# Sliding 16-row-chunk X and Y buffers, a three-slot OUT ring, an interleaved second and first row pass, and a split row-matrix build in the two-layer cross-conv kernel

A Trainium2 kernel in raw Bass, reviewed for correctness before it was run.

## The reference

~~~python
import numpy as np
import jax
import jax.numpy as jnp
def _softmax(x, axis=-1):
    return jax.nn.softmax(x, axis=axis)
def _gelu(x):
    return jax.nn.gelu(x, approximate=True)
def _silu(x):
    return jax.nn.silu(x)
def _sigmoid(x):
    return jax.nn.sigmoid(x)
def _layernorm(x, axis=-1, eps=1e-05):
    m = jnp.mean(x, axis=axis, keepdims=True)
    v = jnp.var(x, axis=axis, keepdims=True)
    return (x - m) / jnp.sqrt(v + eps)
def _scatter_add(tgt, idx, src, axis=0):
    return tgt.at[idx].add(src)
def _segment_sum(src, seg, n):
    return jax.ops.segment_sum(src, seg, n)
kernel_name = 'mk_conv_seq_d2_conv_nchw16_r2_a29974'
def setup_inputs(seed: int=0):
    np.random.seed(seed)
    _w = jnp.asarray
    def _rec_inputs():
        import jax
        import jax.numpy as jnp
        _gk = jax.random.key(seed)
        x = -7.109e-05 + 0.9999 * jax.random.normal(jax.random.fold_in(_gk, 1), (1, 16, 1024, 1024), jnp.float32)
        return x
    x = _rec_inputs()
    def _L0_conv_setup():
        import jax, jax.numpy as jnp
        import numpy as np
        B, H, T, S = (1, 16, 1024, 1024)
        G, I = (1, 2)
        M = H // G
        key = jax.random.key(seed)
        ks = jax.random.split(key, 8)
        scale = 0.02
        return {'inputs': jax.random.normal(ks[0], (B, H, T, S), dtype=jnp.float32), 'w': jax.random.normal(ks[1], (G, M, M), dtype=jnp.float32) * scale, 'qw1': jax.random.normal(ks[2], (B, T, G, I, M), dtype=jnp.float32) * scale, 'qw2': jax.random.normal(ks[3], (B, T, G, I, M), dtype=jnp.float32) * scale, 'kw1': jax.random.normal(ks[4], (B, S, G, I, M), dtype=jnp.float32) * scale, 'kw2': jax.random.normal(ks[5], (B, S, G, I, M), dtype=jnp.float32) * scale, 'qdd': jax.random.normal(ks[6], (B, T, G, M), dtype=jnp.float32) * scale, 'kdd': jax.random.normal(ks[7], (B, S, G, M), dtype=jnp.float32) * scale}
    _L0_conv_all = _L0_conv_setup()
    _L0_conv_in = {k: v for k, v in _L0_conv_all.items() if k in ('w', 'qw1', 'qw2', 'kw1', 'kw2', 'qdd', 'kdd')}
    del _L0_conv_all
    def _L1_conv_setup():
        import jax, jax.numpy as jnp
        import numpy as np
        B, H, T, S = (1, 16, 1024, 1024)
        G, I = (1, 2)
        M = H // G
        key = jax.random.key(seed)
        ks = jax.random.split(key, 8)
        scale = 0.02
        return {'inputs': jax.random.normal(ks[0], (B, H, T, S), dtype=jnp.float32), 'w': jax.random.normal(ks[1], (G, M, M), dtype=jnp.float32) * scale, 'qw1': jax.random.normal(ks[2], (B, T, G, I, M), dtype=jnp.float32) * scale, 'qw2': jax.random.normal(ks[3], (B, T, G, I, M), dtype=jnp.float32) * scale, 'kw1': jax.random.normal(ks[4], (B, S, G, I, M), dtype=jnp.float32) * scale, 'kw2': jax.random.normal(ks[5], (B, S, G, I, M), dtype=jnp.float32) * scale, 'qdd': jax.random.normal(ks[6], (B, T, G, M), dtype=jnp.float32) * scale, 'kdd': jax.random.normal(ks[7], (B, S, G, M), dtype=jnp.float32) * scale}
    _L1_conv_all = _L1_conv_setup()
    _L1_conv_in = {k: v for k, v in _L1_conv_all.items() if k in ('w', 'qw1', 'qw2', 'kw1', 'kw2', 'qdd', 'kdd')}
    del _L1_conv_all
    return {'x': x, 'L0_conv_w': _L0_conv_in['w'], 'L0_conv_qw1': _L0_conv_in['qw1'], 'L0_conv_qw2': _L0_conv_in['qw2'], 'L0_conv_kw1': _L0_conv_in['kw1'], 'L0_conv_kw2': _L0_conv_in['kw2'], 'L0_conv_qdd': _L0_conv_in['qdd'], 'L0_conv_kdd': _L0_conv_in['kdd'], 'L1_conv_w': _L1_conv_in['w'], 'L1_conv_qw1': _L1_conv_in['qw1'], 'L1_conv_qw2': _L1_conv_in['qw2'], 'L1_conv_kw1': _L1_conv_in['kw1'], 'L1_conv_kw2': _L1_conv_in['kw2'], 'L1_conv_qdd': _L1_conv_in['qdd'], 'L1_conv_kdd': _L1_conv_in['kdd']}
def reference(x, L0_conv_w, L0_conv_qw1, L0_conv_qw2, L0_conv_kw1, L0_conv_kw2, L0_conv_qdd, L0_conv_kdd, L1_conv_w, L1_conv_qw1, L1_conv_qw2, L1_conv_kw1, L1_conv_kw2, L1_conv_qdd, L1_conv_kdd):
    import jax
    import jax.numpy as jnp
    def _L0_conv_ref(inputs, w, qw1, qw2, kw1, kw2, qdd, kdd):
        import jax, jax.numpy as jnp
        import numpy as np
        B, H, T, S = (1, 16, 1024, 1024)
        G, I = (1, 2)
        M = H // G
        b, h, t, s = inputs.shape
        x = inputs.reshape(b, G, h // G, t, s)
        wI = w + jnp.eye(w.shape[-1], dtype=w.dtype)
        ret = jnp.einsum('BGMTS,GMN->BGNTS', x, wI)
        hq = jnp.einsum('BGMTS,BTGIM->BGITS', x, qw1)
        ret = ret + jnp.einsum('BGITS,BTGIM->BGMTS', hq, qw2)
        hk = jnp.einsum('BGMTS,BSGIM->BGITS', x, kw1)
        ret = ret + jnp.einsum('BGITS,BSGIM->BGMTS', hk, kw2)
        ret = ret + x * qdd.transpose(0, 2, 3, 1)[:, :, :, :, None]
        ret = ret + x * kdd.transpose(0, 2, 3, 1)[:, :, :, None, :]
        return ret.reshape(b, h, t, s)
    def _L1_conv_ref(inputs, w, qw1, qw2, kw1, kw2, qdd, kdd):
        import jax, jax.numpy as jnp
        import numpy as np
        B, H, T, S = (1, 16, 1024, 1024)
        G, I = (1, 2)
        M = H // G
        b, h, t, s = inputs.shape
        x = inputs.reshape(b, G, h // G, t, s)
        wI = w + jnp.eye(w.shape[-1], dtype=w.dtype)
        ret = jnp.einsum('BGMTS,GMN->BGNTS', x, wI)
        hq = jnp.einsum('BGMTS,BTGIM->BGITS', x, qw1)
        ret = ret + jnp.einsum('BGITS,BTGIM->BGMTS', hq, qw2)
        hk = jnp.einsum('BGMTS,BSGIM->BGITS', x, kw1)
        ret = ret + jnp.einsum('BGITS,BSGIM->BGMTS', hk, kw2)
        ret = ret + x * qdd.transpose(0, 2, 3, 1)[:, :, :, :, None]
        ret = ret + x * kdd.transpose(0, 2, 3, 1)[:, :, :, None, :]
        return ret.reshape(b, h, t, s)
    def _gn(v, G=8, eps=1e-05):
        B_, C_, H_, W_ = v.shape
        g = v.reshape(B_, G, C_ // G, H_, W_)
        m = jnp.mean(g, axis=(2, 3, 4), keepdims=True)
        s = jnp.var(g, axis=(2, 3, 4), keepdims=True)
        return ((g - m) / jnp.sqrt(s + eps)).reshape(v.shape)
    def _ln_c(v, eps=1e-06):
        m = jnp.mean(v, axis=1, keepdims=True)
        s = jnp.var(v, axis=1, keepdims=True)
        return (v - m) / jnp.sqrt(s + eps)
    def _ln_t(v, eps=1e-05):
        m = jnp.mean(v, axis=-1, keepdims=True)
        s = jnp.var(v, axis=-1, keepdims=True)
        return (v - m) / jnp.sqrt(s + eps)
    def _to_tokens(v):
        B_, C_, H_, W_ = v.shape
        return v.reshape(B_, C_, H_ * W_).transpose(0, 2, 1)
    def _from_tokens(t, like):
        B_, C_, H_, W_ = like.shape
        return t.transpose(0, 2, 1).reshape(B_, C_, H_, W_)
    x = _L0_conv_ref(x, L0_conv_w, L0_conv_qw1, L0_conv_qw2, L0_conv_kw1, L0_conv_kw2, L0_conv_qdd, L0_conv_kdd)
    x = _L1_conv_ref(x, L1_conv_w, L1_conv_qw1, L1_conv_qw2, L1_conv_kw1, L1_conv_kw2, L1_conv_qdd, L1_conv_kdd)
    return x
_drawn_inputs = setup_inputs
def setup_inputs(seed=0):
    import zlib
    import numpy as np
    out = dict(_drawn_inputs(seed))
    spreads = {}
    factors = {'L0_conv_qw1': 8.0,
     'L0_conv_qw2': 8.0,
     'L0_conv_kw1': 8.0,
     'L0_conv_kw2': 8.0,
     'L0_conv_qdd': 2.851,
     'L0_conv_kdd': 2.847,
     'L1_conv_qw1': 8.0,
     'L1_conv_qw2': 8.0,
     'L1_conv_kw1': 8.0,
     'L1_conv_kw2': 8.0,
     'L1_conv_qdd': 2.851,
     'L1_conv_kdd': 2.847}
    for name, (base, spread) in spreads.items():
        noise = np.random.default_rng([zlib.crc32(name.encode()), seed]).standard_normal(out[name].shape)
        drawn = base * np.exp(spread * noise) if base else spread * noise
        out[name] = jnp.asarray(drawn.astype(out[name].dtype))
    for name, factor in factors.items():
        out[name] = (out[name] * factor).astype(out[name].dtype)
    return out
~~~

## The kernel before

This version passed the check below.

~~~python
import concourse.bass as bass
from concourse import mybir
from contextlib import ExitStack
P = 128
CH = 16
SPLIT = P // CH
T, S = 1024, 1024
COLS = S // SPLIT
ROWS = 128
BLOCKS = T // ROWS
RANK = 2
LAYERS = 2
GRP = 4
GROUPS = ROWS // GRP
RING = 4
AHEAD = 3
LAG = 2
CHUNK = 32
CHUNKS = ROWS // CHUNK
CGROUPS = CHUNK // GRP
PARAMS = 2 * RANK * CH + CH
DMA = 16
ATURN = 4
TBANKS = CH // GRP
def cross_conv_kernel(nc, x, row_params, col_params, w, out):
    f32 = mybir.dt.float32
    ALU = mybir.AluOpType
    ACT = mybir.ActivationFunctionType
    ctx = ExitStack()
    with ctx:
        def sb(name, shape):
            return ctx.enter_context(nc.sbuf_tensor(name, shape, f32))
        def sem(name):
            return ctx.enter_context(nc.semaphore(name))
        X = sb("X", [P, ROWS, COLS])
        Y = sb("Y", [P, ROWS, COLS])
        OUT = sb("OUT", [P, 2, CHUNK, COLS])
        RT = [sb(f"RT{l}", [P, ROWS, CH]) for l in range(LAYERS)]
        RS = [sb(f"RS{l}", [P, COLS, CH]) for l in range(LAYERS)]
        WA = sb("WA", [P, RING, GRP, SPLIT, CH])
        WB = sb("WB", [P, RING, GRP, SPLIT, CH])
        ident = sb("ident", [P, P])
        mask = sb("mask", [P, SPLIT])
        PROD = sb("PROD", [P, RANK, CH, CH])
        QP = sb("QP", [P, LAYERS, PARAMS])
        scratch = OUT[:, :, :, :].rearrange("p a b c -> p (a b c)")
        area = SPLIT * CH * CH
        def part(start, size):
            return scratch[:, start:start + size]
        AT = [part(l * area, area).rearrange("t (p c n) -> t p c n", p=SPLIT, c=CH) for l in range(LAYERS)]
        AS = [part((1 + l) * area, area).rearrange("s (p c n) -> s p c n", p=SPLIT, c=CH) for l in range(LAYERS)]
        ASTMP = WB[:, :, :, :, :].rearrange("s r j p c -> s (r j p c)").rearrange(
            "s (p c n) -> s p c n", p=SPLIT, c=CH)
        KP = [part((1 + LAYERS) * area + l * SPLIT * PARAMS, SPLIT * PARAMS).rearrange("s (p v) -> s p v", p=SPLIT)
              for l in range(LAYERS)]
        WI = [part((1 + LAYERS) * area + LAYERS * SPLIT * PARAMS + l * CH * CH, CH * CH)
              .rearrange("s (c n) -> s c n", c=CH) for l in range(LAYERS)]
        PA = [ctx.enter_context(nc.psum_tensor(f"PA{i}", [P, GRP, P], f32)) for i in range(RING)]
        PB = [ctx.enter_context(nc.psum_tensor(f"PB{i}", [P, GRP, P], f32)) for i in range(RING)]
        x_loaded = [sem(f"x_loaded{j}") for j in range(CHUNKS)]
        q_loaded = sem("q_loaded")
        k_loaded = sem("k_loaded")
        consts_ready = sem("consts_ready")
        pool_step = sem("pool_step")
        dve_step = sem("dve_step")
        at_step = sem("at_step")
        at_ready = sem("at_ready")
        as_ready = sem("as_ready")
        r_full = sem("r_full")
        r_done = sem("r_done")
        wa_ready = sem("wa_ready")
        wb_ready = sem("wb_ready")
        a_full = sem("a_full")
        a_done = sem("a_done")
        b_full = sem("b_full")
        b_done = sem("b_done")
        stored = [sem(f"stored{b}") for b in range(2)]
        def before_t1(k):
            return 2 * GROUPS * k
        def before_s2(k):
            return 2 * GROUPS * k + GROUPS
        def before_s1(k):
            return 2 * GROUPS * k
        def before_t2(k):
            return 2 * GROUPS * k + GROUPS
        def before_r(k):
            return TBANKS + LAYERS * TBANKS + LAYERS * TBANKS * k
        def first(k):
            return isinstance(k, int) and k == 0
        def columns(buf, s):
            return buf[:, :, :].rearrange("p t s -> p s t")[:, bass.ds(s, GRP), :]
        def rows(buf, t):
            return buf[:, bass.ds(t, GRP), :]
        def spread(engine, dst, compact, at, ready):
            r = compact[:, bass.ds(at, GRP), :].unsqueeze(2).broadcast_to([P, GRP, SPLIT, CH])
            m = mask[:, :].unsqueeze(1).unsqueeze(3).broadcast_to([P, GRP, SPLIT, CH])
            engine.tensor_tensor(dst, r, m, ALU.mult).then_inc(ready, 1)
        block = ctx.enter_context(nc.Block())
        @block.sync
        def _(sp):
            def load_rows(l, k):
                w1, w2, dd = row_params[l]
                for src, at, size in ((w1, 0, RANK * CH), (w2, RANK * CH, RANK * CH), (dd, 2 * RANK * CH, CH)):
                    sp.dma_start(QP[:, l, at:at + size], src[bass.ds(k * ROWS, ROWS), :]).then_inc(q_loaded, DMA)
            def load_x(k, j):
                for p in range(SPLIT):
                    sp.dma_start(X[CH * p:CH * (p + 1), CHUNK * j:CHUNK * (j + 1), :],
                                 x[:, bass.ds(k * ROWS + CHUNK * j, CHUNK), COLS * p:COLS * (p + 1)]
                                 ).then_inc(x_loaded[j], DMA)
            def store(k, j):
                sp.wait_ge(b_done, before_t2(k) + CGROUPS * (j + 1))
                for p in range(SPLIT):
                    sp.dma_start(out[:, bass.ds(k * ROWS + CHUNK * j, CHUNK), COLS * p:COLS * (p + 1)],
                                 OUT[CH * p:CH * (p + 1), j % 2, :, :]).then_inc(stored[j % 2], DMA)
            load_rows(0, 0)
            for j in range(CHUNKS):
                load_x(0, j)
            sp.wait_ge(at_ready, 1)
            load_rows(1, 0)
            load_rows(0, 1)
            with sp.Fori(0, BLOCKS - 1) as k:
                for j in range(CHUNKS):
                    store(k, j)
                    load_x(k + 1, j)
                sp.wait_ge(at_ready, 1 + LAYERS * (k + 1))
                load_rows(1, k + 1)
                load_rows(0, (k + 2) % BLOCKS)
            for j in range(CHUNKS):
                store(BLOCKS - 1, j)
            for b in range(2):
                sp.wait_ge(stored[b], DMA * SPLIT * BLOCKS * CHUNKS // 2)
        @block.gpsimd
        def _(pool):
            nc.gpsimd.memset(ident[:, :], 0.0).then_inc(pool_step, 1)
            nc.gpsimd.memset(mask[:, :], 1.0).then_inc(pool_step, 1)
            pool.wait_ge(pool_step, 2)
            nc.gpsimd.affine_select(out=ident[:, :], in_=ident[:, :], compare_op=ALU.not_equal, fill=1.0,
                                    base=0, pattern=[[-1, P]], channel_multiplier=1).then_inc(consts_ready, 1)
            nc.gpsimd.affine_select(out=mask[:, :], in_=mask[:, :], compare_op=ALU.is_ge, fill=0.0,
                                    base=0, pattern=[[-CH, SPLIT]], channel_multiplier=1).then_inc(pool_step, 1)
            pool.wait_ge(pool_step, 3)
            nc.gpsimd.affine_select(out=mask[:, :], in_=mask[:, :], compare_op=ALU.is_ge, fill=0.0,
                                    base=CH - 1, pattern=[[CH, SPLIT]], channel_multiplier=-1
                                    ).then_inc(consts_ready, 1)
            pool.wait_ge(consts_ready, 2)
            def row_matrices(l, before):
                shape = [P, CH, CH]
                q1, q2 = ([QP[:, l, (RANK * j + i) * CH:(RANK * j + i + 1) * CH] for i in range(RANK)]
                          for j in range(2))
                for i in range(RANK):
                    nc.gpsimd.tensor_tensor(PROD[:, i], q1[i].unsqueeze(2).broadcast_to(shape),
                                            q2[i].unsqueeze(1).broadcast_to(shape), ALU.mult).then_inc(at_step, 1)
                pool.wait_ge(at_step, before + RANK)
                diagonal = PROD[:, 0].rearrange("t c n -> t (c n)")[:, 0:CH * CH:CH + 1]
                nc.gpsimd.tensor_tensor(diagonal, diagonal, QP[:, l, 2 * RANK * CH:PARAMS], ALU.add
                                        ).then_inc(at_step, 1)
                pool.wait_ge(at_step, before + RANK + 1)
                wide = [P, SPLIT, CH * CH]
                flat = [PROD[:, i].rearrange("t c n -> t (c n)").unsqueeze(1).broadcast_to(wide) for i in range(RANK)]
                nc.gpsimd.tensor_tensor(AT[l].rearrange("t p c n -> t p (c n)"), flat[0], flat[1], ALU.add
                                        ).then_inc(at_ready, 1)
            def both_row_matrices(k):
                steps = RANK + 1
                pool.wait_ge(q_loaded, DMA * 3 * (1 + LAYERS) + DMA * 3 * LAYERS * k)
                if first(k):
                    pool.wait_ge(r_full, before_r(0))
                else:
                    for b in range(2):
                        pool.wait_ge(stored[b], DMA * SPLIT * (CHUNKS // 2) * k)
                for n, l in enumerate((1, 0)):
                    pool.wait_ge(at_ready, 1 + n + LAYERS * k)
                    row_matrices(l, steps * (1 + n) + steps * LAYERS * k)
            pool.wait_ge(q_loaded, DMA * 3)
            row_matrices(0, 0)
            pool.wait_ge(r_done, TBANKS)
            for i in range(RING):
                spread(nc.gpsimd, WA[:, i], RT[0], GRP * i, wa_ready)
            with pool.Fori(1, GROUPS // RING) as it:
                for i in range(RING):
                    pool.wait_ge(a_full, RING * it + i - RING + 1)
                    spread(nc.gpsimd, WA[:, i], RT[0], GRP * (RING * it + i), wa_ready)
            def phase(compact, before, start, end, copied):
                with pool.Fori(start, end) as it:
                    pool.wait_ge(r_done, copied)
                    for i in range(RING):
                        pool.wait_ge(a_full, before + RING * it + i - RING + 1)
                        spread(nc.gpsimd, WA[:, i], compact, GRP * (RING * it + i), wa_ready)
            def s2_weights(k):
                phase(RS[1], before_s2(k), 0, ATURN, before_r(k))
                both_row_matrices(k)
                phase(RS[1], before_s2(k), ATURN, GROUPS // RING, before_r(k))
            def t1_weights(k):
                phase(RT[0], before_t1(k), 0, GROUPS // RING, before_r(k))
            s2_weights(0)
            t1_weights(1)
            with pool.Fori(1, BLOCKS - 1) as k:
                s2_weights(k)
                t1_weights(k + 1)
            s2_weights(BLOCKS - 1)
        @block.scalar
        def _(act):
            for l in range(LAYERS):
                w1, w2, dd = col_params[l]
                for src, at, size in ((w1, 0, RANK * CH), (w2, RANK * CH, RANK * CH), (dd, 2 * RANK * CH, CH)):
                    act.dma_start(KP[l][:, :, at:at + size], src.rearrange("(p s) v -> s p v", p=SPLIT)
                                  ).then_inc(k_loaded, DMA)
                act.dma_start(WI[l], w[l].unsqueeze(0).broadcast_to([P, CH, CH])).then_inc(k_loaded, DMA)
            def copy_compact(dst, before):
                for i in range(TBANKS):
                    act.wait_ge(r_full, before + i + 1)
                    nc.scalar.activation(dst[:, :, :].rearrange("p t n -> p n t")[:, GRP * i:GRP * (i + 1), :],
                                         PA[i][:, :, :], ACT.Copy).then_inc(r_done, 1)
            def copy_groups(dst, before):
                with act.Fori(0, GROUPS // RING) as it:
                    for i in range(RING):
                        act.wait_ge(a_full, before + RING * it + i + 1)
                        nc.scalar.activation(dst(GRP * (RING * it + i)), PA[i][:, :, :], ACT.Copy
                                             ).then_inc(a_done, 1)
            copy_compact(RT[0], 0)
            copy_groups(lambda at: rows(Y, at), before_t1(0))
            for l in range(LAYERS):
                copy_compact(RS[l], TBANKS * (1 + l))
            def s_phase(k):
                def copy(i, g):
                    act.wait_ge(a_full, before_s2(k) + g + 1)
                    nc.scalar.activation(columns(X, GRP * g), PA[i][:, :, :], ACT.Copy).then_inc(a_done, 1)
                turns = (GROUPS - RING - LAG) // RING
                with act.Fori(0, turns) as it:
                    for i in range(RING):
                        copy(i, RING * it + i)
                for g in range(RING * turns, GROUPS - RING - LAG):
                    copy(g % RING, g)
                act.wait_ge(wa_ready, before_s2(k))
                if not first(k):
                    act.wait_ge(wb_ready, before_s1(k))
                copy_compact(RT[1], before_r(k))
                copy_compact(RT[0], before_r(k) + TBANKS)
                for g in range(GROUPS - RING - LAG, GROUPS):
                    copy(g % RING, g)
            def block_steps(k):
                s_phase(k)
                copy_groups(lambda at: rows(Y, at), before_t1(k + 1))
            block_steps(0)
            with act.Fori(1, BLOCKS - 1) as k:
                block_steps(k)
            s_phase(BLOCKS - 1)
        @block.vector
        def _(dve):
            step = [0]
            def chained(instruction):
                step[0] += 1
                instruction.then_inc(dve_step, 1)
                dve.wait_ge(dve_step, step[0])
            def column_matrices(l):
                shape = [P, SPLIT, CH, CH]
                kw = [[KP[l][:, :, (RANK * j + i) * CH:(RANK * j + i + 1) * CH] for i in range(RANK)]
                      for j in range(2)]
                dd = KP[l][:, :, 2 * RANK * CH:PARAMS]
                for i in range(RANK):
                    chained(nc.vector.tensor_tensor((AS[l], ASTMP)[i], kw[0][i].unsqueeze(3).broadcast_to(shape),
                                                    kw[1][i].unsqueeze(2).broadcast_to(shape), ALU.mult))
                chained(nc.vector.tensor_tensor(AS[l], AS[l], ASTMP, ALU.add))
                diagonal = AS[l].rearrange("s p c n -> s p (c n)")[:, :, 0:CH * CH:CH + 1]
                chained(nc.vector.tensor_tensor(diagonal, diagonal, dd, ALU.add))
                wi = WI[l].rearrange("s c n -> s (c n)")
                chained(nc.vector.tensor_scalar(wi[:, 0:CH * CH:CH + 1], wi[:, 0:CH * CH:CH + 1], 1.0, None,
                                                ALU.add))
                nc.vector.tensor_tensor(AS[l], AS[l], WI[l].unsqueeze(1).broadcast_to(shape), ALU.add
                                        ).then_inc(as_ready, 1)
            def add_columns(i, k, g):
                dve.wait_ge(b_full, before_s1(k) + g + 1)
                at = columns(Y, GRP * g)
                nc.vector.tensor_tensor(at, PB[i][:, :, :], at, ALU.add).then_inc(b_done, 1)
            def add_rows(i, k, j, g):
                dve.wait_ge(b_full, before_t2(k) + CGROUPS * j + g + 1)
                nc.vector.tensor_tensor(OUT[:, j % 2, bass.ds(GRP * g, GRP), :], PB[i][:, :, :],
                                        rows(X, CHUNK * j + GRP * g), ALU.add).then_inc(b_done, 1)
            def s_phase(k):
                with dve.Fori(0, GROUPS // RING - 1) as it:
                    dve.wait_ge(a_done, before_s2(k))
                    for i in range(RING):
                        spread(nc.vector, WB[:, (i + AHEAD) % RING], RS[0], GRP * (RING * it + i + AHEAD), wb_ready)
                        add_columns(i, k, RING * it + i)
                for i in range(RING):
                    g = GROUPS - RING + i + AHEAD
                    if g == GROUPS:
                        dve.wait_ge(r_done, before_r(k) + TBANKS)
                    compact, g = (RS[0], g) if g < GROUPS else (RT[1], g - GROUPS)
                    spread(nc.vector, WB[:, (i + AHEAD) % RING], compact, GRP * g, wb_ready)
                    add_columns(i, k, GROUPS - RING + i)
            def t_phase(k, last):
                for j in range(CHUNKS):
                    whole = CGROUPS // RING - (j == CHUNKS - 1)
                    with dve.Fori(0, whole) as it:
                        dve.wait_ge(a_done, before_t1(k + 1))
                        dve.wait_ge(r_full, before_r(k + 1))
                        if j >= 2 or not first(k):
                            dve.wait_ge(stored[j % 2], DMA * SPLIT * (CHUNKS // 2 * k + j // 2))
                        for i in range(RING):
                            spread(nc.vector, WB[:, (i + AHEAD) % RING], RT[1],
                                   CHUNK * j + GRP * (RING * it + i + AHEAD), wb_ready)
                            add_rows(i, k, j, RING * it + i)
                for i in range(RING):
                    g = GROUPS - RING + i + AHEAD
                    if g < GROUPS:
                        spread(nc.vector, WB[:, (i + AHEAD) % RING], RT[1], GRP * g, wb_ready)
                    elif not last:
                        spread(nc.vector, WB[:, (i + AHEAD) % RING], RS[0], GRP * (g - GROUPS), wb_ready)
                    add_rows(i, k, CHUNKS - 1, CGROUPS - RING + i)
            dve.wait_ge(k_loaded, DMA * 4 * LAYERS)
            for l in range(LAYERS):
                column_matrices(l)
                dve.wait_ge(as_ready, l + 1)
            dve.wait_ge(consts_ready, 2)
            dve.wait_ge(r_done, 2 * TBANKS)
            for i in range(AHEAD):
                spread(nc.vector, WB[:, i], RS[0], GRP * i, wb_ready)
            s_phase(0)
            t_phase(0, False)
            with dve.Fori(1, BLOCKS - 1) as k:
                s_phase(k)
                t_phase(k, False)
            s_phase(BLOCKS - 1)
            t_phase(BLOCKS - 1, True)
        @block.tensor
        def _(pe):
            def transpose_compact(src, copied=None):
                by_n = src.rearrange("t p c n -> t (p c) n")
                for i in range(TBANKS):
                    if copied is not None:
                        pe.wait_ge(r_done, copied + i + 1)
                    for j in range(GRP):
                        last = nc.tensor.transpose(PA[i][:, j, :], by_n[:, :, GRP * i + j], ident[:, :])
                    last.then_inc(r_full, 1)
            def multiply(bank, weights, moving, full):
                for j in range(GRP):
                    last = nc.tensor.matmul(bank[:, j, :], weights[:, j].rearrange("p q n -> p (q n)"), moving(j),
                                            start=True, stop=True)
                last.then_inc(full, 1)
            def row(buf, t):
                return buf[:, bass.ds(t, 1), :].rearrange("p t s -> p (t s)")
            def column(buf, s):
                return buf[:, :, bass.ds(s, 1)].rearrange("p t s -> p (t s)")
            def t1(i, k, g):
                pe.wait_ge(wa_ready, before_t1(k) + g + 1)
                if not (first(k) and isinstance(g, int) and g < RING):
                    pe.wait_ge(a_done, before_t1(k) + g - RING + 1)
                multiply(PA[i], WA[:, i], lambda j: row(X, GRP * g + j), a_full)
            def s2(i, k, g):
                pe.wait_ge(wa_ready, before_s2(k) + g + 1)
                pe.wait_ge(a_done, before_s2(k) + g - RING + 1)
                pe.wait_ge(b_done, before_s1(k) + g + 1)
                multiply(PA[i], WA[:, i], lambda j: column(Y, GRP * g + j), a_full)
            def s1(i, k, g):
                pe.wait_ge(wb_ready, before_s1(k) + g + 1)
                if not (first(k) and isinstance(g, int) and g < RING):
                    pe.wait_ge(b_done, before_s1(k) + g - RING + 1)
                multiply(PB[i], WB[:, i], lambda j: column(X, GRP * g + j), b_full)
            def t2(i, k, g):
                pe.wait_ge(wb_ready, before_t2(k) + g + 1)
                pe.wait_ge(b_done, before_t2(k) + g - RING + 1)
                multiply(PB[i], WB[:, i], lambda j: row(Y, GRP * g + j), b_full)
            def t1_chunk(k, j):
                if first(k) and j == 0:
                    pe.wait_ge(x_loaded[0], DMA * SPLIT)
                    for g in range(CGROUPS):
                        t1(g % RING, k, g)
                    return
                with pe.Fori(0, CGROUPS // RING) as it:
                    pe.wait_ge(x_loaded[j], DMA * SPLIT * (k + 1))
                    for i in range(RING):
                        t1(i, k, CGROUPS * j + RING * it + i)
            def t2_chunk(k, j):
                with pe.Fori(0, CGROUPS // RING) as it:
                    for i in range(RING):
                        t2(i, k, CGROUPS * j + RING * it + i)
            def s_phase(k):
                for g in range(RING):
                    s1(g, k, g)
                    if g >= LAG:
                        s2(g - LAG, k, g - LAG)
                with pe.Fori(1, GROUPS // RING - 1) as it:
                    for i in range(RING):
                        s1(i, k, RING * it + i)
                        s2((i - LAG) % RING, k, RING * it + i - LAG)
                pe.wait_ge(a_done, before_s2(k) + GROUPS - RING - LAG)
                pe.wait_ge(at_ready, 2 + LAYERS * k)
                transpose_compact(AT[1])
                pe.wait_ge(at_ready, 3 + LAYERS * k)
                transpose_compact(AT[0], before_r(k))
                for g in range(GROUPS - RING, GROUPS):
                    s1(g % RING, k, g)
                    if g == GROUPS - RING:
                        pe.wait_ge(r_done, before_r(k + 1))
                    s2((g - LAG) % RING, k, g - LAG)
                for g in range(GROUPS - LAG, GROUPS):
                    s2(g % RING, k, g)
            pe.wait_ge(consts_ready, 1)
            pe.wait_ge(at_ready, 1)
            transpose_compact(AT[0])
            pe.wait_ge(r_done, TBANKS)
            for j in range(CHUNKS):
                t1_chunk(0, j)
            pe.wait_ge(a_done, GROUPS)
            for l in range(LAYERS):
                pe.wait_ge(as_ready, l + 1)
                transpose_compact(AS[l], TBANKS * l if l else None)
            pe.wait_ge(r_done, before_r(0))
            def block_steps(k):
                s_phase(k)
                t2_chunk(k, 0)
                for j in range(1, CHUNKS):
                    t2_chunk(k, j)
                    t1_chunk(k + 1, j - 1)
                t1_chunk(k + 1, CHUNKS - 1)
            block_steps(0)
            with pe.Fori(1, BLOCKS - 1) as k:
                block_steps(k)
            s_phase(BLOCKS - 1)
            for j in range(CHUNKS):
                t2_chunk(BLOCKS - 1, j)
_LAYER_INPUTS = ['w', 'qw1', 'qw2', 'qdd', 'kw1', 'kw2', 'kdd']
def kernel(**inputs):
    import numpy as _np
    import concourse.bacc as _bacc
    from concourse import mybir as _mybir
    from concourse.bass_utils import run_bass_kernel_spmd as _run
    nc = _bacc.Bacc("TRN2", target_bir_lowering=False, num_devices=1, dynamic_dma_scratch_size=4096)
    arrays, aps = {}, {}
    for name in ['x'] + [f"L{l}_conv_{n}" for l in range(2) for n in _LAYER_INPUTS]:
        a = _np.ascontiguousarray(inputs[name])
        a = a.reshape(a.shape[1:]) if name == 'x' or name.endswith('_w') else a.reshape(a.shape[1], -1)
        arrays[f"in_{name}_dram"] = a
        aps[name] = nc.dram_tensor(f"in_{name}_dram", a.shape, _mybir.dt.from_np(a.dtype),
                                   kind="ExternalInput").ap()
    out = nc.dram_tensor("out_0_dram", (1,) + tuple(arrays["in_x_dram"].shape), _mybir.dt.float32,
                         kind="ExternalOutput").ap()
    cross_conv_kernel(
        nc, aps['x'],
        [tuple(aps[f"L{l}_conv_{n}"] for n in ('qw1', 'qw2', 'qdd')) for l in range(2)],
        [tuple(aps[f"L{l}_conv_{n}"] for n in ('kw1', 'kw2', 'kdd')) for l in range(2)],
        [aps[f"L{l}_conv_w"] for l in range(2)],
        out[0])
    r = _run(nc, [arrays], core_ids=[0])
    return r.results[0]["out_0_dram"]
~~~

## The change

The change gives `X` and `Y` one spare chunk of 16 rows. Consecutive blocks alternate between two overlapping windows, so the first chunk of the next block can be loaded while the current block is still in use. The second-layer row pass visits chunks 1 to 7 and then 0, and the next block's first-layer row pass follows it group by group on the tensor engine. `OUT` becomes a ring of three chunk slots with one store semaphore each, and the start-up parameters move into the spare rows of `X`. The two row matrices are built at separate points of the s2 weight stream to smooth the Pool engine's load.

~~~diff
--- before.py
+++ after.py
@@ -14,14 +14,14 @@
 GROUPS = ROWS // GRP
 RING = 4
 AHEAD = 3
 LAG = 2
-CHUNK = 32
+CHUNK = RING * GRP
 CHUNKS = ROWS // CHUNK
-CGROUPS = CHUNK // GRP
+SLOTS = 3
 PARAMS = 2 * RANK * CH + CH
 DMA = 16
-ATURN = 4
+AT_TURNS = (2, 4)
 TBANKS = CH // GRP
 def cross_conv_kernel(nc, x, row_params, col_params, w, out):
     f32 = mybir.dt.float32
     ALU = mybir.AluOpType
@@ -31,11 +31,11 @@
         def sb(name, shape):
             return ctx.enter_context(nc.sbuf_tensor(name, shape, f32))
         def sem(name):
             return ctx.enter_context(nc.semaphore(name))
-        X = sb("X", [P, ROWS, COLS])
-        Y = sb("Y", [P, ROWS, COLS])
-        OUT = sb("OUT", [P, 2, CHUNK, COLS])
+        X = sb("X", [P, ROWS + CHUNK, COLS])
+        Y = sb("Y", [P, ROWS + CHUNK, COLS])
+        OUT = sb("OUT", [P, SLOTS, CHUNK, COLS])
         RT = [sb(f"RT{l}", [P, ROWS, CH]) for l in range(LAYERS)]
         RS = [sb(f"RS{l}", [P, COLS, CH]) for l in range(LAYERS)]
         WA = sb("WA", [P, RING, GRP, SPLIT, CH])
         WB = sb("WB", [P, RING, GRP, SPLIT, CH])
@@ -44,17 +44,18 @@
         PROD = sb("PROD", [P, RANK, CH, CH])
         QP = sb("QP", [P, LAYERS, PARAMS])
         scratch = OUT[:, :, :, :].rearrange("p a b c -> p (a b c)")
         area = SPLIT * CH * CH
-        def part(start, size):
-            return scratch[:, start:start + size]
+        behind = X[:, ROWS:ROWS + CHUNK, :].rearrange("p a b -> p (a b)")
+        def part(start, size, of=scratch):
+            return of[:, start:start + size]
         AT = [part(l * area, area).rearrange("t (p c n) -> t p c n", p=SPLIT, c=CH) for l in range(LAYERS)]
         AS = [part((1 + l) * area, area).rearrange("s (p c n) -> s p c n", p=SPLIT, c=CH) for l in range(LAYERS)]
         ASTMP = WB[:, :, :, :, :].rearrange("s r j p c -> s (r j p c)").rearrange(
             "s (p c n) -> s p c n", p=SPLIT, c=CH)
-        KP = [part((1 + LAYERS) * area + l * SPLIT * PARAMS, SPLIT * PARAMS).rearrange("s (p v) -> s p v", p=SPLIT)
+        KP = [part(l * SPLIT * PARAMS, SPLIT * PARAMS, behind).rearrange("s (p v) -> s p v", p=SPLIT)
               for l in range(LAYERS)]
-        WI = [part((1 + LAYERS) * area + LAYERS * SPLIT * PARAMS + l * CH * CH, CH * CH)
+        WI = [part(LAYERS * SPLIT * PARAMS + l * CH * CH, CH * CH, behind)
               .rearrange("s (c n) -> s c n", c=CH) for l in range(LAYERS)]
         PA = [ctx.enter_context(nc.psum_tensor(f"PA{i}", [P, GRP, P], f32)) for i in range(RING)]
         PB = [ctx.enter_context(nc.psum_tensor(f"PB{i}", [P, GRP, P], f32)) for i in range(RING)]
         x_loaded = [sem(f"x_loaded{j}") for j in range(CHUNKS)]
@@ -73,9 +74,9 @@
         a_full = sem("a_full")
         a_done = sem("a_done")
         b_full = sem("b_full")
         b_done = sem("b_done")
-        stored = [sem(f"stored{b}") for b in range(2)]
+        stored = [sem(f"stored{b}") for b in range(SLOTS)]
         def before_t1(k):
             return 2 * GROUPS * k
         def before_s2(k):
             return 2 * GROUPS * k + GROUPS
@@ -84,12 +85,20 @@
         def before_t2(k):
             return 2 * GROUPS * k + GROUPS
         def before_r(k):
             return TBANKS + LAYERS * TBANKS + LAYERS * TBANKS * k
+        def place(k):
+            return CHUNK * (k % 2), ROWS * (k % 2)
+        def chunk_at(k, j):
+            return CHUNK * j if j else place(k)[1]
+        def t2_chunk_at(o):
+            return (o + 1) % CHUNKS
+        def stores_before(k, o, slot):
+            return DMA * SPLIT * (len(range(slot, CHUNKS, SLOTS)) * k + len(range(slot, o, SLOTS)))
         def first(k):
             return isinstance(k, int) and k == 0
-        def columns(buf, s):
-            return buf[:, :, :].rearrange("p t s -> p s t")[:, bass.ds(s, GRP), :]
+        def columns(buf, k, s):
+            return buf[:, bass.ds(place(k)[0], ROWS), bass.ds(s, GRP)].rearrange("p t s -> p s t")
         def rows(buf, t):
             return buf[:, bass.ds(t, GRP), :]
         def spread(engine, dst, compact, at, ready):
             r = compact[:, bass.ds(at, GRP), :].unsqueeze(2).broadcast_to([P, GRP, SPLIT, CH])
@@ -103,33 +112,41 @@
                 for src, at, size in ((w1, 0, RANK * CH), (w2, RANK * CH, RANK * CH), (dd, 2 * RANK * CH, CH)):
                     sp.dma_start(QP[:, l, at:at + size], src[bass.ds(k * ROWS, ROWS), :]).then_inc(q_loaded, DMA)
             def load_x(k, j):
                 for p in range(SPLIT):
-                    sp.dma_start(X[CH * p:CH * (p + 1), CHUNK * j:CHUNK * (j + 1), :],
+                    sp.dma_start(X[CH * p:CH * (p + 1), bass.ds(chunk_at(k, j), CHUNK), :],
                                  x[:, bass.ds(k * ROWS + CHUNK * j, CHUNK), COLS * p:COLS * (p + 1)]
                                  ).then_inc(x_loaded[j], DMA)
-            def store(k, j):
-                sp.wait_ge(b_done, before_t2(k) + CGROUPS * (j + 1))
+            def store(k, o):
                 for p in range(SPLIT):
-                    sp.dma_start(out[:, bass.ds(k * ROWS + CHUNK * j, CHUNK), COLS * p:COLS * (p + 1)],
-                                 OUT[CH * p:CH * (p + 1), j % 2, :, :]).then_inc(stored[j % 2], DMA)
+                    sp.dma_start(out[:, bass.ds(k * ROWS + CHUNK * t2_chunk_at(o), CHUNK), COLS * p:COLS * (p + 1)],
+                                 OUT[CH * p:CH * (p + 1), o % SLOTS, :, :]).then_inc(stored[o % SLOTS], DMA)
+            def block_steps(k, loads, load_ahead):
+                for o in range(CHUNKS):
+                    sp.wait_ge(b_done, before_t2(k) + RING * (o + 1))
+                    if loads and o + 1 < CHUNKS:
+                        load_x(k + 1, o + 1)
+                    store(k, o)
+                if load_ahead:
+                    load_x(k + 2, 0)
+                if loads:
+                    sp.wait_ge(at_ready, 1 + LAYERS * (k + 1))
+                    load_rows(1, k + 1)
+                    load_rows(0, (k + 2) % BLOCKS)
             load_rows(0, 0)
             for j in range(CHUNKS):
                 load_x(0, j)
             sp.wait_ge(at_ready, 1)
             load_rows(1, 0)
             load_rows(0, 1)
-            with sp.Fori(0, BLOCKS - 1) as k:
-                for j in range(CHUNKS):
-                    store(k, j)
-                    load_x(k + 1, j)
-                sp.wait_ge(at_ready, 1 + LAYERS * (k + 1))
-                load_rows(1, k + 1)
-                load_rows(0, (k + 2) % BLOCKS)
-            for j in range(CHUNKS):
-                store(BLOCKS - 1, j)
-            for b in range(2):
-                sp.wait_ge(stored[b], DMA * SPLIT * BLOCKS * CHUNKS // 2)
+            sp.wait_ge(as_ready, LAYERS)
+            load_x(1, 0)
+            with sp.Fori(0, BLOCKS - 2) as k:
+                block_steps(k, True, True)
+            block_steps(BLOCKS - 2, True, False)
+            block_steps(BLOCKS - 1, False, False)
+            for slot in range(SLOTS):
+                sp.wait_ge(stored[slot], stores_before(BLOCKS, 0, slot))
         @block.gpsimd
         def _(pool):
             nc.gpsimd.memset(ident[:, :], 0.0).then_inc(pool_step, 1)
             nc.gpsimd.memset(mask[:, :], 1.0).then_inc(pool_step, 1)
@@ -158,19 +175,19 @@
                 wide = [P, SPLIT, CH * CH]
                 flat = [PROD[:, i].rearrange("t c n -> t (c n)").unsqueeze(1).broadcast_to(wide) for i in range(RANK)]
                 nc.gpsimd.tensor_tensor(AT[l].rearrange("t p c n -> t p (c n)"), flat[0], flat[1], ALU.add
                                         ).then_inc(at_ready, 1)
-            def both_row_matrices(k):
+            def row_matrices_of(k, l):
                 steps = RANK + 1
+                n = (1, 0).index(l)
                 pool.wait_ge(q_loaded, DMA * 3 * (1 + LAYERS) + DMA * 3 * LAYERS * k)
                 if first(k):
                     pool.wait_ge(r_full, before_r(0))
                 else:
-                    for b in range(2):
-                        pool.wait_ge(stored[b], DMA * SPLIT * (CHUNKS // 2) * k)
-                for n, l in enumerate((1, 0)):
-                    pool.wait_ge(at_ready, 1 + n + LAYERS * k)
-                    row_matrices(l, steps * (1 + n) + steps * LAYERS * k)
+                    for slot in range(SLOTS):
+                        pool.wait_ge(stored[slot], stores_before(k, 0, slot))
+                pool.wait_ge(at_ready, 1 + n + LAYERS * k)
+                row_matrices(l, steps * (1 + n) + steps * LAYERS * k)
             pool.wait_ge(q_loaded, DMA * 3)
             row_matrices(0, 0)
             pool.wait_ge(r_done, TBANKS)
             for i in range(RING):
@@ -185,11 +202,13 @@
                     for i in range(RING):
                         pool.wait_ge(a_full, before + RING * it + i - RING + 1)
                         spread(nc.gpsimd, WA[:, i], compact, GRP * (RING * it + i), wa_ready)
             def s2_weights(k):
-                phase(RS[1], before_s2(k), 0, ATURN, before_r(k))
-                both_row_matrices(k)
-                phase(RS[1], before_s2(k), ATURN, GROUPS // RING, before_r(k))
+                phase(RS[1], before_s2(k), 0, AT_TURNS[0], before_r(k))
+                row_matrices_of(k, 1)
+                phase(RS[1], before_s2(k), *AT_TURNS, before_r(k))
+                row_matrices_of(k, 0)
+                phase(RS[1], before_s2(k), AT_TURNS[1], GROUPS // RING, before_r(k))
             def t1_weights(k):
                 phase(RT[0], before_t1(k), 0, GROUPS // RING, before_r(k))
             s2_weights(0)
             t1_weights(1)
@@ -209,22 +228,26 @@
                 for i in range(TBANKS):
                     act.wait_ge(r_full, before + i + 1)
                     nc.scalar.activation(dst[:, :, :].rearrange("p t n -> p n t")[:, GRP * i:GRP * (i + 1), :],
                                          PA[i][:, :, :], ACT.Copy).then_inc(r_done, 1)
-            def copy_groups(dst, before):
-                with act.Fori(0, GROUPS // RING) as it:
-                    for i in range(RING):
-                        act.wait_ge(a_full, before + RING * it + i + 1)
-                        nc.scalar.activation(dst(GRP * (RING * it + i)), PA[i][:, :, :], ACT.Copy
+            def t1_copies(k):
+                for i in range(RING):
+                    act.wait_ge(a_full, before_t1(k) + i + 1)
+                    nc.scalar.activation(rows(Y, chunk_at(k, 0) + GRP * i), PA[i][:, :, :], ACT.Copy
+                                         ).then_inc(a_done, 1)
+                with act.Fori(1, CHUNKS) as j:
+                    for i in range(RING):
+                        act.wait_ge(a_full, before_t1(k) + RING * j + i + 1)
+                        nc.scalar.activation(rows(Y, CHUNK * j + GRP * i), PA[i][:, :, :], ACT.Copy
                                              ).then_inc(a_done, 1)
             copy_compact(RT[0], 0)
-            copy_groups(lambda at: rows(Y, at), before_t1(0))
+            t1_copies(0)
             for l in range(LAYERS):
                 copy_compact(RS[l], TBANKS * (1 + l))
             def s_phase(k):
                 def copy(i, g):
                     act.wait_ge(a_full, before_s2(k) + g + 1)
-                    nc.scalar.activation(columns(X, GRP * g), PA[i][:, :, :], ACT.Copy).then_inc(a_done, 1)
+                    nc.scalar.activation(columns(X, k, GRP * g), PA[i][:, :, :], ACT.Copy).then_inc(a_done, 1)
                 turns = (GROUPS - RING - LAG) // RING
                 with act.Fori(0, turns) as it:
                     for i in range(RING):
                         copy(i, RING * it + i)
@@ -238,9 +261,9 @@
                 for g in range(GROUPS - RING - LAG, GROUPS):
                     copy(g % RING, g)
             def block_steps(k):
                 s_phase(k)
-                copy_groups(lambda at: rows(Y, at), before_t1(k + 1))
+                t1_copies(k + 1)
             block_steps(0)
             with act.Fori(1, BLOCKS - 1) as k:
                 block_steps(k)
             s_phase(BLOCKS - 1)
@@ -268,14 +291,17 @@
                 nc.vector.tensor_tensor(AS[l], AS[l], WI[l].unsqueeze(1).broadcast_to(shape), ALU.add
                                         ).then_inc(as_ready, 1)
             def add_columns(i, k, g):
                 dve.wait_ge(b_full, before_s1(k) + g + 1)
-                at = columns(Y, GRP * g)
+                at = columns(Y, k, GRP * g)
                 nc.vector.tensor_tensor(at, PB[i][:, :, :], at, ALU.add).then_inc(b_done, 1)
-            def add_rows(i, k, j, g):
-                dve.wait_ge(b_full, before_t2(k) + CGROUPS * j + g + 1)
-                nc.vector.tensor_tensor(OUT[:, j % 2, bass.ds(GRP * g, GRP), :], PB[i][:, :, :],
-                                        rows(X, CHUNK * j + GRP * g), ALU.add).then_inc(b_done, 1)
+            def add_rows(i, k, o):
+                dve.wait_ge(b_full, before_t2(k) + RING * o + i + 1)
+                nc.vector.tensor_tensor(OUT[:, o % SLOTS, GRP * i:GRP * (i + 1), :], PB[i][:, :, :],
+                                        rows(X, chunk_at(k, t2_chunk_at(o)) + GRP * i), ALU.add).then_inc(b_done, 1)
+            def t2_weights(slot, g):
+                row = CHUNK * t2_chunk_at(g // RING) + GRP * (g % RING)
+                spread(nc.vector, WB[:, slot], RT[1], row, wb_ready)
             def s_phase(k):
                 with dve.Fori(0, GROUPS // RING - 1) as it:
                     dve.wait_ge(a_done, before_s2(k))
                     for i in range(RING):
@@ -284,30 +310,26 @@
                 for i in range(RING):
                     g = GROUPS - RING + i + AHEAD
                     if g == GROUPS:
                         dve.wait_ge(r_done, before_r(k) + TBANKS)
-                    compact, g = (RS[0], g) if g < GROUPS else (RT[1], g - GROUPS)
-                    spread(nc.vector, WB[:, (i + AHEAD) % RING], compact, GRP * g, wb_ready)
+                    if g < GROUPS:
+                        spread(nc.vector, WB[:, (i + AHEAD) % RING], RS[0], GRP * g, wb_ready)
+                    else:
+                        t2_weights((i + AHEAD) % RING, g - GROUPS)
                     add_columns(i, k, GROUPS - RING + i)
             def t_phase(k, last):
-                for j in range(CHUNKS):
-                    whole = CGROUPS // RING - (j == CHUNKS - 1)
-                    with dve.Fori(0, whole) as it:
-                        dve.wait_ge(a_done, before_t1(k + 1))
-                        dve.wait_ge(r_full, before_r(k + 1))
-                        if j >= 2 or not first(k):
-                            dve.wait_ge(stored[j % 2], DMA * SPLIT * (CHUNKS // 2 * k + j // 2))
-                        for i in range(RING):
-                            spread(nc.vector, WB[:, (i + AHEAD) % RING], RT[1],
-                                   CHUNK * j + GRP * (RING * it + i + AHEAD), wb_ready)
-                            add_rows(i, k, j, RING * it + i)
-                for i in range(RING):
-                    g = GROUPS - RING + i + AHEAD
-                    if g < GROUPS:
-                        spread(nc.vector, WB[:, (i + AHEAD) % RING], RT[1], GRP * g, wb_ready)
-                    elif not last:
-                        spread(nc.vector, WB[:, (i + AHEAD) % RING], RS[0], GRP * (g - GROUPS), wb_ready)
-                    add_rows(i, k, CHUNKS - 1, CGROUPS - RING + i)
+                dve.wait_ge(a_done, before_t1(k + 1))
+                dve.wait_ge(r_full, before_r(k + 1))
+                for o in range(CHUNKS):
+                    if o >= SLOTS or not first(k):
+                        dve.wait_ge(stored[o % SLOTS], stores_before(k, o, o % SLOTS))
+                    for i in range(RING):
+                        g = RING * o + i + AHEAD
+                        if g < GROUPS:
+                            t2_weights((i + AHEAD) % RING, g)
+                        elif not last:
+                            spread(nc.vector, WB[:, (i + AHEAD) % RING], RS[0], GRP * (g - GROUPS), wb_ready)
+                        add_rows(i, k, o)
             dve.wait_ge(k_loaded, DMA * 4 * LAYERS)
             for l in range(LAYERS):
                 column_matrices(l)
                 dve.wait_ge(as_ready, l + 1)
@@ -338,43 +360,33 @@
                                             start=True, stop=True)
                 last.then_inc(full, 1)
             def row(buf, t):
                 return buf[:, bass.ds(t, 1), :].rearrange("p t s -> p (t s)")
-            def column(buf, s):
-                return buf[:, :, bass.ds(s, 1)].rearrange("p t s -> p (t s)")
-            def t1(i, k, g):
+            def column(buf, k, s):
+                return buf[:, bass.ds(place(k)[0], ROWS), bass.ds(s, 1)].rearrange("p t s -> p (t s)")
+            def t1(i, k, j):
+                if i == 0:
+                    pe.wait_ge(x_loaded[j], DMA * SPLIT * (k + 1))
+                g = RING * j + i
                 pe.wait_ge(wa_ready, before_t1(k) + g + 1)
-                if not (first(k) and isinstance(g, int) and g < RING):
+                if g >= RING or not first(k):
                     pe.wait_ge(a_done, before_t1(k) + g - RING + 1)
-                multiply(PA[i], WA[:, i], lambda j: row(X, GRP * g + j), a_full)
+                multiply(PA[i], WA[:, i], lambda r: row(X, chunk_at(k, j) + GRP * i + r), a_full)
             def s2(i, k, g):
                 pe.wait_ge(wa_ready, before_s2(k) + g + 1)
                 pe.wait_ge(a_done, before_s2(k) + g - RING + 1)
                 pe.wait_ge(b_done, before_s1(k) + g + 1)
-                multiply(PA[i], WA[:, i], lambda j: column(Y, GRP * g + j), a_full)
+                multiply(PA[i], WA[:, i], lambda r: column(Y, k, GRP * g + r), a_full)
             def s1(i, k, g):
                 pe.wait_ge(wb_ready, before_s1(k) + g + 1)
                 if not (first(k) and isinstance(g, int) and g < RING):
                     pe.wait_ge(b_done, before_s1(k) + g - RING + 1)
-                multiply(PB[i], WB[:, i], lambda j: column(X, GRP * g + j), b_full)
-            def t2(i, k, g):
+                multiply(PB[i], WB[:, i], lambda r: column(X, k, GRP * g + r), b_full)
+            def t2(i, k, o):
+                g = RING * o + i
                 pe.wait_ge(wb_ready, before_t2(k) + g + 1)
                 pe.wait_ge(b_done, before_t2(k) + g - RING + 1)
-                multiply(PB[i], WB[:, i], lambda j: row(Y, GRP * g + j), b_full)
-            def t1_chunk(k, j):
-                if first(k) and j == 0:
-                    pe.wait_ge(x_loaded[0], DMA * SPLIT)
-                    for g in range(CGROUPS):
-                        t1(g % RING, k, g)
-                    return
-                with pe.Fori(0, CGROUPS // RING) as it:
-                    pe.wait_ge(x_loaded[j], DMA * SPLIT * (k + 1))
-                    for i in range(RING):
-                        t1(i, k, CGROUPS * j + RING * it + i)
-            def t2_chunk(k, j):
-                with pe.Fori(0, CGROUPS // RING) as it:
-                    for i in range(RING):
-                        t2(i, k, CGROUPS * j + RING * it + i)
+                multiply(PB[i], WB[:, i], lambda r: row(Y, chunk_at(k, t2_chunk_at(o)) + GRP * i + r), b_full)
             def s_phase(k):
                 for g in range(RING):
                     s1(g, k, g)
                     if g >= LAG:
@@ -399,34 +411,37 @@
             pe.wait_ge(at_ready, 1)
             transpose_compact(AT[0])
             pe.wait_ge(r_done, TBANKS)
             for j in range(CHUNKS):
-                t1_chunk(0, j)
+                for i in range(RING):
+                    t1(i, 0, j)
             pe.wait_ge(a_done, GROUPS)
             for l in range(LAYERS):
                 pe.wait_ge(as_ready, l + 1)
                 transpose_compact(AS[l], TBANKS * l if l else None)
             pe.wait_ge(r_done, before_r(0))
             def block_steps(k):
                 s_phase(k)
-                t2_chunk(k, 0)
-                for j in range(1, CHUNKS):
-                    t2_chunk(k, j)
-                    t1_chunk(k + 1, j - 1)
-                t1_chunk(k + 1, CHUNKS - 1)
+                for o in range(CHUNKS + 1):
+                    for i in range(RING):
+                        if o < CHUNKS:
+                            t2(i, k, o)
+                        if o > 0:
+                            t1(i, k + 1, o - 1)
             block_steps(0)
             with pe.Fori(1, BLOCKS - 1) as k:
                 block_steps(k)
             s_phase(BLOCKS - 1)
-            for j in range(CHUNKS):
-                t2_chunk(BLOCKS - 1, j)
+            for o in range(CHUNKS):
+                for i in range(RING):
+                    t2(i, BLOCKS - 1, o)
 _LAYER_INPUTS = ['w', 'qw1', 'qw2', 'qdd', 'kw1', 'kw2', 'kdd']
 def kernel(**inputs):
     import numpy as _np
     import concourse.bacc as _bacc
     from concourse import mybir as _mybir
     from concourse.bass_utils import run_bass_kernel_spmd as _run
-    nc = _bacc.Bacc("TRN2", target_bir_lowering=False, num_devices=1, dynamic_dma_scratch_size=4096)
+    nc = _bacc.Bacc("TRN2", target_bir_lowering=False, num_devices=1, dynamic_dma_scratch_size=1024)
     arrays, aps = {}, {}
     for name in ['x'] + [f"L{l}_conv_{n}" for l in range(2) for n in _LAYER_INPUTS]:
         a = _np.ascontiguousarray(inputs[name])
         a = a.reshape(a.shape[1:]) if name == 'x' or name.endswith('_w') else a.reshape(a.shape[1], -1)
~~~

## The check

The check is the build for the chip, then a run in the instruction-level simulator with its race detector on. The run must end, and the outputs must be finite and agree with the reference within bounds. The ways it can end:

A. it passes
B. a data race: two accesses to the same memory (SBUF, PSUM or DRAM) that nothing orders, a PSUM bank conflict among them
C. a semaphore race: a wait that different increments can meet, or an increment or clear that is not ordered with a wait and can change what the wait sees
D. deadlock or hang: instructions wait on each other for ever, whether the build finds the cycle, the simulator stops, or the run times out
E. NaN or inf turns up in an output or on the way
F. wrong values: finite, but they differ from the reference by more than the check allows
G. a read of memory that was never written or still holds another tile's data, or an access out of bounds
H. the build refuses the kernel: no space, an operand or instruction that the hardware rules do not allow, or a check of the builder such as low-precision accumulation
I. the chip stops the program with an error

## The review, before the run

**Space.** `X` and `Y` take 73728 B each and `OUT` 24576. `RT` and `RS` take 32768, `WA` and `WB` 16384, and the small tensors 3232. The sum is 224416 B, plus 1024 of DMA scratch, against 229376. `AT` and `AS` fill `OUT` exactly (3 × 2048 elements). `KP` and `WI` need 1792 of the 2048 elements in `behind`. PSUM is unchanged at eight banks.

**Window and layout.** Even blocks use rows 0..127. Odd blocks use 16..143, with chunk 0 at row 128. Odd columns are therefore rotated in t, but `column(X, k, ..)`, `columns(Y, k, ..)`, `column(Y, k, ..)` and `columns(X, k, ..)` share the rotation, and the column weights do not depend on t. The row passes, `t2_weights` and `store` all go through `chunk_at` and `t2_chunk_at`, so values agree.

**X reuse.** `load_x(k + 1, o + 1)` follows `b_done >= before_t2(k) + RING * (o + 1)`, so `add_rows` has read that chunk. `load_x(k + 2, 0)` comes after all 32 row additions and lands outside window k+1. The KP/WI rows are overwritten only after `sp.wait_ge(as_ready, LAYERS)`, when DVE has finished reading them. Safe.

**Y reuse.** t1(k+1, j) is issued on PE after t2(k, j-1) read the same rows. ACT writes only after that t1's `a_full`. Chunk 0 goes to rows outside window k. Safe.

**OUT and AT.** Per block, the slots get 3, 3 and 2 stores. `stores_before` gives 128 × (n·k + o//3), which matches. Pool waits for all earlier stores (or `r_full` 12 at the start), and DVE waits `r_full >= before_r(k + 1)` before overwriting AT. Safe.

**Rings and deadlock.** The `wb_ready`, `b_done`, `a_full` and `a_done` counts stay at 64 per block. t1(k+1, j) needs a load that depends on `add_rows(k, j-1)`, whose t2 is earlier in PE order. AT[0] is built before weights 16..31, and PE reaches its transposes after s2 group 25. `at_step` offsets are 3·(1+n)+6k. No cycle found.

**Other DMA semaphores.** On `q_loaded`, the next block's loads follow `at_ready`, which follows Pool's wait. Each `stored` slot is waited on by DVE before the next store to it. `x_loaded[1..7]` get their next load only after t2 of the block, which PE issues after its own wait.

**x_loaded[0], the least trusted place.** At start SP issues `load_x(0, 0)`: eight DMAs, 128 counts. After `sp.wait_ge(at_ready, 1)` and `sp.wait_ge(as_ready, LAYERS)` it issues `load_x(1, 0)`, another 128 counts on the same semaphore.

The first PE wait is `pe.wait_ge(x_loaded[j], DMA * SPLIT * (k + 1))` with j=0 and k=0, so 128. `at_ready` 1 depends only on `q_loaded`. `as_ready` 2 depends only on `k_loaded` and DVE arithmetic. Neither shows that the first x load landed, nor that PE passed its wait.

So 128 can be made of seven completions from block 0 and one from block 1, and the wait does not prove that all of chunk 0 has landed. The Trainium skill's DMA page says completion is not FIFO per issuing engine and asks for one semaphore per in-flight slot.

In practice DVE's 2048-element operations delay the second load by roughly 20 µs, so values would come out right. That is timing, not an ordering edge. Later chunk-0 loads are ordered: `load_x(k + 2, 0)` needs t2(k, 7), which PE issues after its wait for t1(k+1, 0). The earlier version loaded block 1's chunk 0 only after block 0's `b_done`, which closed this.

**Builder risk.** `k % 2` now feeds SBUF offsets on every engine but Pool and a DMA with both sides dynamic. The unrolled PE body has many distinct register waits. `(k + 2) % BLOCKS` was already accepted.

Chances: A 25, B 5, C 55, D 2, E 1, F 2, G 2, H 7, I 1.
Forecast: C.

## The result

The version failed with a semaphore race.

~~~text
SemaphoreRace: SP (I-127) increments semaphore 100:x_loaded0 from 128 to 144 and is not ordered after PE (I-3621)'s wait for it >= 128, which can be met by SP (I-55) (incremented it to 16), SP (I-56) (incremented it to 32), SP (I-57) (incremented it to 48), SP (I-58) (incremented it to 64), SP (I-59) (incremented it to 80), SP (I-60) (incremented it to 96), SP (I-61) (incremented it to 112), SP (I-62) (incremented it to 128) and also by SP (I-56) (incremented it to 32), SP (I-57) (incremented it to 48), SP (I-58) (incremented it to 64), SP (I-59) (incremented it to 80), SP (I-60) (incremented it to 96), SP (I-61) (incremented it to 112), SP (I-62) (incremented it to 128) and this update: on hardware the wait may pass after either.
~~~

## The repair

A later version passed the same check. Against the failing version:

~~~diff
--- before.py
+++ after.py
@@ -139,6 +139,7 @@
             load_rows(1, 0)
             load_rows(0, 1)
             sp.wait_ge(as_ready, LAYERS)
+            sp.wait_ge(a_full, RING)
             load_x(1, 0)
             with sp.Fori(0, BLOCKS - 2) as k:
                 block_steps(k, True, True)
~~~

## Why

**The fault.** One semaphore, `x_loaded[0]`, counts two batches of loads at start-up, and nothing orders the second batch after the wait for the first. SP issues `load_x(0, j)` for every chunk, then `load_rows(1, 0)` and `load_rows(0, 1)`, and then these new lines:

`sp.wait_ge(as_ready, LAYERS)`
`load_x(1, 0)`

Each `load_x` is eight DMAs of 16 counts. The first batch takes `x_loaded[0]` to 128 and the second to 256. PE's first wait on it is `pe.wait_ge(x_loaded[j], DMA * SPLIT * (k + 1))` with j = 0 and k = 0, which is 128.

**Counting the message out.** I-55 to I-62 are the eight DMAs of `load_x(0, 0)`. The other seven chunks of block 0 take 56 more, I-63 to I-118. If each wait is one instruction, `at_ready` is I-119, the six row-parameter loads are I-120 to I-125, and `as_ready` is I-126. I-127, the instruction the tool names, is then the first DMA of `load_x(1, 0)`.

The tool lists two sets of eight increments that can meet the wait. One is I-55 to I-62. The other is I-56 to I-62 plus I-127. Under the second, the first DMA's increment is not among those that meet the wait, so the wait does not prove one definite set of loads.

**Why SP's existing waits do not order it.**
- `at_ready` 1 comes from Pool's `row_matrices(0, 0)`, which waits for `q_loaded` and its own steps.
- `as_ready` 2 comes from DVE's `column_matrices`, which waits for `k_loaded` and its own chain. DVE's first wait on anything derived from PE, `dve.wait_ge(r_done, 2 * TBANKS)`, comes later.

Neither passes through PE or through the completion of the first x load. `as_ready` has another job: it keeps the new rows off `KP` and `WI`, which sit in `behind`.

In the passing version, block 1's chunk 0 was loaded only after `store(k, j)` had waited on `b_done`, which follows PE's wait in t1 for block 0's chunk 0. Moving that load ahead removed the edge.

**The repair.** The single added line is `sp.wait_ge(a_full, RING)`. Only `multiply` on `PA` banks increments `a_full`. `transpose_compact` increments `r_full`. The first four increments of `a_full` are therefore t1 groups 0 to 3 of block 0, which are all of chunk 0. PE issues them after its wait for 128.

When SP passes the new wait, PE has passed its own, so only I-55 to I-62 can have met it. This is a real ordering edge and cures the fault. It cannot deadlock on the load it guards, because those four groups need block 0's chunk 0, the start-up row matrix, its transposes, ACT's copies of them and the `WA` weights made from those, and none of these waits for that load.

A count of 1 would already place SP behind PE's wait (not run). The `as_ready` wait is still needed beside it, since t1 of block 0 does not depend on DVE's matrices.

**What has nothing to do with it.** The later `load_x(k + 2, 0)` was already ordered. It follows all 32 row additions of block k, so it follows t2(k, 7), which PE issues after its wait in t1 for block k + 1, chunk 0. The windows, the three `OUT` slots, the split matrix build and the smaller DMA scratch all stand unchanged in the version that passed.

**Not settled.** The report shows no output of the failing version. It does not show whether the first load would ever really finish after the second.

## On a chip

It could do harm: t1 of block 0 would read rows of `X` that had not landed, and wrong values would follow with no error. The Trainium skill's page "DMA: Bandwidth & Descriptors" supports the mechanism, since it says completion is not FIFO per issuing engine and reports stale partitions on trn2 when two DMAs in flight shared a semaphore. How likely it is here is not shown; the second batch does wait behind DVE's matrix work.

## The review in hindsight

The review named the fault and chose the right letter. The deciding step was to ask what each SP wait proves: "Neither shows that the first x load landed, nor that PE passed its wait." It then gave the mixture the tool reports, "seven completions from block 0 and one from block 1". It separated this start-up load from the in-loop `load_x(k + 2, 0)` by following PE's order, and the one-line repair agrees.

Two remarks were less certain. "so values would come out right" rests on a timing estimate, as the review itself says, and no output of the failing version is shown. "Builder risk" raised a doubt, counted in the 7 for H, that did not come true: the repaired version keeps the changed addressing and passed.

## What to carry to other kernels

When a prefetch is moved earlier, list every wait on the semaphore it increments, and check that the issuing engine has an edge from an engine that has waited for the full count of the earlier loads, signalled after that wait, or has itself waited for that count. A wait that makes the destination bytes free, such as `as_ready` here, need not order the semaphore's count. Check the start-up code apart from the loop, since a steady-state edge may not exist on the first trip. Two remedies to weigh are a semaphore of its own for each load in flight, and a wait for something every consumer signals after its own wait; whether the destination bytes are free is a separate check.
